# A change to a kernel

A Trainium2 kernel in raw Bass. Each change is traced through the code before it is run; then its result is given, and at the end why.

## The inputs

From the reference program:

~~~python
kernel_name = 'mk_cond_resid_d2_seqx_r4_dc1de0'
~~~

The reference program's inputs, by name, type and shape:

~~~text
x: float32 [16, 256, 256]
cond_64: float32 [16, 64]
mask_BxS_bf1: bool [16, 256]
L0_cond_g_norm: float32 [256]
L0_cond_Wq: float32 [256, 1024]
L0_cond_Wkv: float32 [256, 128]
L0_cond_q_scale: float32 [64]
L0_cond_k_scale: float32 [64]
L0_cond_null_attn_bias: float32 [16]
L0_cond_w0: float32 [1, 256]
L0_cond_b0: float32 [256]
L0_cond_g0: float32 [256]
L0_cond_w1: float32 [256, 256]
L0_cond_b1: float32 [256]
L0_cond_g1: float32 [256]
L0_cond_w2: float32 [256, 16]
L0_cond_b2: float32 [16]
L0_cond_Wout: float32 [1024, 256]
L0_cond_g_out: float32 [256]
L1_cond_wt: float32 [8, 256]
L1_cond_wg: float32 [8, 64]
L1_cond_w_gate: float32 [8, 256, 128]
L1_cond_w_up: float32 [8, 256, 128]
L1_cond_w_down: float32 [8, 128, 256]
L1_cond_sw_gate: float32 [256, 256]
L1_cond_sw_up: float32 [256, 256]
L1_cond_sw_down: float32 [256, 256]
~~~

## The kernel

This version passes the check below. Parts that the changes do not touch are left out, as marked.

~~~python
from contextlib import ExitStack
import numpy as np
import concourse.bass as bass
from concourse import mybir
ALU = mybir.AluOpType
ACT = mybir.ActivationFunctionType
AX = mybir.AxisListType.X
F32 = mybir.dt.float32
BF16 = mybir.dt.bfloat16
F32R = mybir.dt.float32r
U8 = mybir.dt.uint8
U32 = mybir.dt.uint32
I32 = mybir.dt.int32
P = 128
B, N, D = 16, 256, 256
HEADS, DH = 16, 64
PAIRS = HEADS // 2
KC = D // P
E, SHARED = 8, 2
BLOCKS = E + SHARED
COND = 64
NULL_ROWS = 64
TOK = 512
TILES = TOK // P
BB = TOK // N
ROUNDS = B * N // TOK
GROUPS = 4
STEPS = 4
ALL = GROUPS * STEPS
GH = 2 * STEPS
KVN = 2 * DH + HEADS
LN_EPS = 1e-5
# ... lines 33 to 41 stand in the diff
    te.matmul(dst, a_lo, b_hi, start=False, stop=False)
    return te.matmul(dst, a_hi, b_lo, start=False, stop=stop)
class Events:
    def __init__(self, sem, per, base=0):
        self.sem, self.per, self.base = sem, per, base
    def at(self, r, c):
        return r * self.per + (c + self.base)
def need(eng, ev, r, c):
    value = ev.at(r, c)
    if isinstance(value, int) and value <= ev.base:
        return
    eng.wait_ge(ev.sem, value)
def stand(eng, waited):
    eng.sem_inc(waited, 1)
class Chain:
    def __init__(self, ev):
        self.ev, self.r, self.c = ev, 0, 0
    def start(self, r):
        self.r, self.c = r, 0
    def link(self, eng, ins):
        self.c += 1
        assert self.c <= self.ev.per
        ins.then_inc(self.ev.sem, 1)
# ... lines 65 to 73 stand in the diff
    out_t = out.rearrange("(r t p) d -> r p t d", t=TILES, p=P)
    with ExitStack() as ctx:
        def sb(name, shape, dt=F32):
            return ctx.enter_context(nc.sbuf_tensor(name, shape, dt))
        def ps(name, shape):
            return ctx.enter_context(nc.psum_tensor(name, shape, F32))
        def events(name, per, base=0):
# ... lines 81 to 88 stand in the diff
        null_bias = sb("null_bias", [P, HEADS])
        Unull = sb("Unull", [P, D])
# ... lines 91 to 93 left out
        ident = sb("ident", [P, P])
# ... lines 95 to 99 left out
        xnT = [sb(f"xnT_{part}", [P, KC, TOK], F32R) for part in ("hi", "lo")]
# ... lines 101 to 105 left out
        T_SIZE = 2 * GH * (N + 1 + P + 1)
        work = sb("work", [P, T_SIZE])
# ... lines 108 to 114 stand in the diff
              for i in range(2)]
        T0 = [work[:, 2 * GH * (N + 1) + i * GH * (P + 1):2 * GH * (N + 1) + (i + 1) * GH * (P + 1)]
# ... lines 117 to 131 left out
        kss = sb("kss", [P, TILES])
        rk = sb("rk", [P, TILES])
# ... lines 134 to 144 stand in the diff
        lgx = sb("lgx", [P, TILES])
        lgc = sb("lgc", [P, TILES, E])
# ... lines 147 to 153 left out
        oh1 = sb("oh1", [P, TILES, E])
        oh2 = sb("oh2", [P, TILES, E])
# ... lines 156 to 173 stand in the diff
        pst = misc[:, 8:20].rearrange("p (t s) -> p t s", t=2)
        pmv = misc[:, 20:24].rearrange("p (t s) -> p t s", t=2)
# ... lines 176 to 190 left out
        Wq_in = qs[:, 0:KC, :]
        wprod = qs[:, KC:2 * KC, :].rearrange("p c (h d) -> p (c h) d", h=HEADS)
        Wkvn_in = work[:, 4096:4096 + KC * KVN].rearrange("p (c k) -> p c k", c=KC)
        psS = ps("psS", [P, 2, 512])
# ... lines 195 to 202 stand in the diff
        pre_v = events("pre_v", 0)
        pre_p = events("pre_p", 0)
# ... lines 205 to 216 stand in the diff
        mk_done = events("mk_done", 1)
        kss_done = events("kss_done", 1)
# ... lines 219 to 227 left out
        pn_done = events("pn_done", GROUPS)
# ... lines 229 to 235 stand in the diff
        ysum = events("ysum", TILES, 1)
        vchain = {n: Chain(events("v_" + n, k)) for n, k in
# ... lines 238 to 241 left out
        sq_done = events("sq_done", TILES)
# ... lines 243 to 246 left out
        x1T_a = events("x1T_a", 1)
        lex_done = events("lex_done", 1)
        wT_done = events("wT_done", 1)
# ... lines 250 to 255 left out
        hw_done = events("hw_done", E, 1)
# ... lines 257 to 267 left out
        x1T_ps = events("x1T_ps", 2)
# ... lines 269 to 275 stand in the diff
        PRE_SMALL = 16 * 12
# ... lines 277 to 280 left out
        def _(sp):
            sp.sem_inc(wscr_in.sem, wscr_in.base)
            sp.sem_inc(out_in.sem, out_in.base)
            sp.dma_start(rows_b, rows[0:5, :].rearrange("n d -> (n d)").rearrange("(a m) -> a m", a=1)
                         .to_broadcast([P, 5 * D])).then_inc(ld_small.sem, 16)
            sp.dma_start(gout[:], rows[5:6, :].to_broadcast([P, D])).then_inc(ld_small.sem, 16)
            sp.dma_start(smalls_b[:, 0:224], smalls.to_broadcast([P, 224])).then_inc(ld_small.sem, 16)
            sp.dma_start(w1s, w1).then_inc(ld_small.sem, 16)
            sp.dma_start(w2s, w2).then_inc(ld_small.sem, 16)
            sp.dma_start(vnull[0:DH, :], condR[1:2, :].rearrange("a d -> d a")).then_inc(ld_small.sem, 16)
            sp.dma_start(vnull[DH:P, :], condR[1:2, :].rearrange("a d -> d a")).then_inc(ld_small.sem, 16)
            sp.dma_start(gn, gnorm).then_inc(ld_small.sem, 16)
            sp.dma_start(condTs, condT).then_inc(ld_small.sem, 16)
            sp.dma_start(wgTs, wgT).then_inc(ld_small.sem, 16)
            sp.dma_start(Wt[:], wt).then_inc(ld_small.sem, 16)
            sp.dma_start(Wkvn_in[:, :, 0:2 * DH], wkv).then_inc(ld_small.sem, 16)
            def load_norm_x(r):
                need(sp, xn_done, r - 1, TILES)
                stand(sp, waited_sp)
                sp.dma_start(xin[:], x_t[r]).then_inc(xin_in.sem, 16)
            def load_round(r):
                need(sp, mk_done, r - 1, 1)
                stand(sp, waited_sp)
                sp.dma_start(mask8[:], mask[:, bass.ds(r * TOK, TOK)]).then_inc(mask_in.sem, 16)
# ... lines 305 to 311 stand in the diff
                stand(sp, waited_sp)
                sp.dma_start(wscr.ap(), WT[:]).then_inc(wscr_in.sem, 16)
                sp.wait_ge(wscr_in.sem, wscr_in.at(m, 16))
                for e in range(E):
                    if e >= WB_RING:
                        need(sp, hw_done, m, e - WB_RING + 1)
# ... lines 318 to 330 stand in the diff
            sp.wait_ge(pre_d.sem, 16)
            sp.dma_start(bscr2.ap().rearrange("p h j -> h p j"),
                         bass.AP(tensor=bscr, offset=P - 1, ap=[[2 * N, HEADS], [-1, P], [1, N]])) \
# ... lines 334 to 348 stand in the diff
        @block.gpsimd
        def _(pool):
            pool.sem_inc(hw_done.sem, hw_done.base)
            pool.memset(ident[:], 0.0).then_inc(pre_p.sem, 1)
            pool.memset(neghalf[:], -0.5).then_inc(pre_p.sem, 1)
            pool.iota(posi[:], pattern=[[-P, 2]], base=N - 1, channel_multiplier=-1).then_inc(pre_p.sem, 1)
            pool.iota(iota8i[:], pattern=[[1, E]], base=0, channel_multiplier=0).then_inc(pre_p.sem, 1)
# ... lines 356 to 360 left out
            pool.tensor_tensor(nrs, nss, neghalf[:, 0:1], ALU.pow).then_inc(pre_p.sem, 1)
# ... lines 362 to 367 stand in the diff
            def attention(r, moe, following):
                need(pool, kss_done, r, 1)
                pool.tensor_tensor(rk[:], kss[:], neghalf[:, 0:TILES], ALU.pow).then_inc(rk_done.sem, 1)
# ... lines 371 to 391 stand in the diff
                    norm_x(following)
            def weigh(m, k):
# ... lines 394 to 400 stand in the diff
            with pool.Fori(1, ROUNDS - 1) as r:
# ... lines 402 to 406 left out
        def _(act):
            for k, v in enumerate((V_SILU0, V_SILU1)):
                act.wait_ge(pre_v.sem, v)
                act.activation(pe, ph, ACT.Exp, scale=-1.0).then_inc(pre_a.sem, 1)
            def attention(r, moe):
                need(act, xnT_ps, r, 1)
                act.activation(xnT[0][:, 0, :], psT[:, 0, :], ACT.Copy).then_inc(xnT_a.sem, 1)
# ... lines 414 to 422 left out
                for t in range(TILES):
                    if t == 1:
                        need(act, kdT_ps, r, 1)
                        act.activation(KB[0:DH, :, 0, :], psO[0:DH, :].rearrange("p (b j) -> p b j", b=BB),
# ... lines 427 to 441 stand in the diff
                    need(act, qT_ps, r, 2 * t + 1)
# ... lines 443 to 455 stand in the diff
                sl = g % 2
# ... lines 457 to 466 left out
            def turned(r, n):
                need(act, pt1_ps, r, n + 1)
                need(act, pv_ps, r, n - 1)
                act.activation(PT[n % 2][:, :, P:3 * P], psT[:, 0, :].rearrange("p (h c) -> p h c", h=2),
# ... lines 471 to 484 stand in the diff
                act.activation(leaky[k % 2][:], psG[:], ACT.Relu, scale=(1 - LEAKY) / LEAKY) \
                    .then_inc(relu_done.sem, 1)
# ... lines 487 to 495 left out
        def _(dve):
            for ev in (leaky_done, h_done, ysum):
                dve.sem_inc(ev.sem, ev.base)
            count = [0]
            def pre(ins):
                count[0] += 1
                ins.then_inc(pre_v.sem, 1)
                dve.wait_ge(pre_v.sem, count[0])
                return count[0]
# ... lines 505 to 564 left out
            n = pre(dve.tensor_copy(relbuf[:, 0:N], psO[0:HEADS, 0:N]))
# ... lines 566 to 572 stand in the diff
                                      None, ALU.mult))
            pre(dve.tensor_tensor(wprod, Wq_in.rearrange("p c (h d) -> p (c h) d", h=HEADS),
                                  knull.unsqueeze(1).to_broadcast([P, KC * HEADS, DH]), ALU.mult))
            pre(dve.tensor_reduce(wnull, wprod, AX, ALU.add))
            pre(dve.tensor_copy(Wkvn_in[:, :, 2 * DH:], wnull.rearrange("p (c h) -> p c h", c=KC)))
            for src, cols in ((Wkvn_in, slice(0, KVN)), (Wq_in, slice(KVN, KVN + HEADS * DH))):
# ... lines 579 to 585 stand in the diff
                ch = vchain["ln1"]
# ... lines 587 to 591 left out
                stand(dve, waited)
# ... lines 593 to 596 left out
                dve.tensor_scalar(ve[:], mv[:, :, 1], LN_EPS, None, ALU.add).then_inc(ln_var.sem, 1)
            def norm_x(r):
                need(dve, rstd_done, r, 1)
                for t in range(TILES):
                    dve.tensor_scalar(xn[:, t, :], xin[:, t, :], mv[:, t, 0:1], rstd[:, t:t + 1],
                                      ALU.subtract, ALU.mult).then_inc(xn_done.sem, 1)
            def attention(r, moe, following):
                need(dve, xnT_ps, r, 2)
                dve.tensor_copy(xnT[0][:, 1, :], psT[:, 1, :]).then_inc(xnT_v.sem, 1)
                for c, ev in ((0, xnT_a), (1, xnT_v)):
                    need(dve, ev, r, 1)
                    dve.tensor_tensor(xnT[1][:, c, :], psT[:, c, :], xnT[0][:, c, :].bitcast(F32),
                                      ALU.subtract).then_inc(xnT_v.sem, 1)
# ... lines 610 to 617 stand in the diff
                ch.link(dve, dve.tensor_tensor(ksq[:], kvs[:, :, 0:DH], kvs[:, :, 0:DH], ALU.mult))
                ch.link(dve, dve.tensor_reduce(kss[:], ksq[:], AX, ALU.add))
# ... lines 620 to 624 left out
                for i in range(2):
                    ins = dve.tensor_tensor(kd[:, :, i, :], kn[:], qk_scale[:].unsqueeze(1)
# ... lines 627 to 630 left out
                for t in range(TILES):
                    if t == 1:
# ... lines 633 to 640 stand in the diff
                    if t >= 1:
# ... lines 642 to 646 left out
                ch.link(dve, dve.tensor_tensor(null_s[:], null_s[:], null_bias[:].unsqueeze(1)
# ... lines 648 to 668 stand in the diff
                        turned(r, n - LAG)
# ... lines 670 to 679 left out
                stand(dve, waited)
# ... lines 681 to 684 left out
                dve.tensor_scalar(ve2[:], mv2[:, :, 1], LN_EPS, None, ALU.add).then_inc(y_var.sem, 1)
# ... lines 686 to 722 left out
            def scores(r, g, s):
# ... lines 724 to 734 left out
                stand(dve, waited)
# ... lines 736 to 755 left out
            def router(m):
                ch = vchain["router"]
                ch.start(m)
# ... lines 759 to 765 stand in the diff
                dve.tensor_tensor(lgc[:], lg[:], lgx[:].unsqueeze(2).to_broadcast([P, TILES, E]),
                                  ALU.subtract).then_inc(lg_done.sem, 1)
# ... lines 768 to 772 left out
                stand(dve, waited)
# ... lines 774 to 776 left out
                stand(dve, waited)
# ... lines 778 to 790 left out
                ch.link(dve, dve.tensor_tensor(wsel[:], oh1[:], score[:], ALU.mult))
# ... lines 792 to 808 stand in the diff
            with dve.Fori(1, ROUNDS - 1) as r:
# ... lines 810 to 825 stand in the diff
                .then_inc(pre_t.sem, 1)
            for layer in range(2):
                te.wait_ge(pre_v.sem, (V_ACT0, V_ACT1)[layer])
                for t in range(2):
                    for c in range(KC):
                        mm = te.transpose(psS[:, layer, c * N + t * P:c * N + (t + 1) * P],
                                          ph[:, t, c * P:(c + 1) * P], ident[:])
                mm.then_inc(pre_t.sem, 1)
                te.wait_ge(pre_v.sem, (V_HT0, V_HT1)[layer])
                w, n = ((w1s, D), (w2s, HEADS))[layer]
                for t in range(2):
                    for c in range(KC):
                        mm = te.matmul(psT[:, layer, t * n:(t + 1) * n], phT[:, c, t * P:(t + 1) * P],
                                       w[:, c, :], start=(c == 0), stop=(c == KC - 1))
                mm.then_inc(pre_t.sem, 1)
            te.wait_ge(pre_v.sem, V_REL)
# ... lines 842 to 850 stand in the diff
            def attention(r, moe):
                need(te, xn_done, r, TILES)
                for c in range(KC):
                    for t in range(TILES):
                        mm = te.transpose(psT[:, c, t * P:(t + 1) * P], xn[:, t, c * P:(c + 1) * P], ident[:])
                    mm.then_inc(xnT_ps.sem, 1)
# ... lines 857 to 860 left out
                for t in range(TILES):
                    for c in range(KC):
                        mm = products(te, psT[:, t // 2, (t % 2) * 2 * P:(t % 2 + 1) * 2 * P],
                                      [part[:, c, t * P:(t + 1) * P] for part in xnT],
                                      [part[:, c, 0:2 * P] for part in Wqkv], c == 0, c == KC - 1)
                    if t % 2 == 1:
                        mm.then_inc(kv_ps.sem, 1)
# ... lines 868 to 870 left out
                for t in range(TILES):
                    if t == 1:
                        need(te, kvs_done, r, 2)
                        need(te, kd_done, r, 1)
                        for tt in range(TILES):
                            mm = te.transpose(psO[:, tt * P:(tt + 1) * P],
                                              kd[:, tt, :, :].rearrange("p a d -> p (a d)"), ident[:])
# ... lines 878 to 896 stand in the diff
                    need(te, qn_done, r, t + 1)
                    if n >= 4:
                        need(te, qT_a if half == 0 else qT_v, r, t - 1)
                    for q in range(4):
# ... lines 901 to 908 stand in the diff
                need(te, kb_v, r, 1)
                need(te, mk_done, r, 1)
# ... lines 911 to 918 stand in the diff
                        value(r, n - LAG - 1)
# ... lines 920 to 923 left out
                for t in range(TILES):
                    dst = psS[:, t // 2, (t % 2) * D:(t % 2 + 1) * D]
                    for p in range(PAIRS):
# ... lines 927 to 934 stand in the diff
                q0 = bb * N
# ... lines 936 to 944 left out
            def turn(r, n):
# ... lines 946 to 949 left out
                for i in range(2):
                    for j in range(2):
                        mm = te.transpose(psT[:, 0, (2 * i + j) * P:(2 * i + j + 1) * P],
                                          T1[sl][:, 2 * s + i, j * P:(j + 1) * P], ident[:])
                mm.then_inc(pt1_ps.sem, 1)
# ... lines 955 to 957 left out
                for i in range(2):
                    mm = te.transpose(psT[:, 1, i * P:(i + 1) * P], T0[sl][:, 2 * s + i, 0:P], ident[:])
                if s == STEPS - 1:
                    te.transpose(psT[0:GH, 1, 2 * P:3 * P], T0[sl][:, :, P], ident[:])
                    mm = te.transpose(psT[0:GH, 1, 3 * P:4 * P], T1[sl][:, :, N], ident[:])
                mm.then_inc(pt0_ps.sem, 1)
            def value(r, n):
# ... lines 965 to 971 left out
                for i in range(2):
                    mm = te.matmul(psO[i * DH:(i + 1) * DH, P:N], kvs[:, 2 * bb + 1, DH:2 * DH],
                                   PT[n % 2][:, i, N:N + P], start=False, stop=True)
                mm.then_inc(pv_ps.sem, 1)
# ... lines 976 to 1020 stand in the diff
            m = ROUNDS - 1
            turn_x1(m)
# ... lines 1023 to 1030 stand in the diff
    a = {k: np.asarray(v) for k, v in a.items()}
    def chunks(w):
# ... lines 1033 to 1039 stand in the diff
        "condT": cond.T,
        "condR": cond,
        "mask": a["mask_BxS_bf1"].reshape(1, B * N).view(np.uint8),
# ... lines 1043 to 1050 stand in the diff
        "gnorm": a["L0_cond_g_norm"].reshape(KC, P).T,
        "rows": np.stack([a["L0_cond_w0"][0], a["L0_cond_b0"], a["L0_cond_g0"], a["L0_cond_b1"],
# ... lines 1053 to 1068 left out
~~~

## The check

Each version is built for the chip and then run in the instruction-level simulator with its race detector on. The run must end, and the outputs must be finite and agree with the reference within bounds. A version can fail by a data race, a semaphore race, a deadlock, NaN or inf, wrong values, a read of memory that it has not written, or a refusal by the build. The simulator fills memory that was never written with NaN and refuses most reads of bytes that still belong to an earlier tile. The race detector takes semaphore waits and drains, with what follows from them, as order. Queue order serves between TensorE's matmuls and transposes, except in the row-tile case below; on another engine it does not order a compute instruction's write after an earlier compute instruction's read, whatever the distance. It also counts as data races, when nothing orders them, two engines on one PSUM bank and 32-partition quadrant, reads included; two matmuls from different row tiles of one tiling mode into one bank and quadrant; and two Pool instructions in which different Q7 cores both read or both write the same 16 partitions, the cores being counted from each operand's start partition. A wait on an engine's compute instruction covers its earlier compute instructions. Most reads of SBUF or PSUM bytes last written under another tensor's name are refused, padding included.

## Change 1, to the kernel above

~~~diff
--- before.py
+++ after.py
@@ -33,9 +33,13 @@
 BIG = 1e30
 LEAKY = 0.01
 ORDER = list(range(E, BLOCKS)) + list(range(E))
-WB_RING = 4
+WB_RING = 2
+H_RING = 3
+W_RING = 3
 LAG = 4
-AT_STEP = {0: 6, 2: 7, 16: 8, 18: 9}
+GATE_AT = {0: 5, 3: 6, 6: 7, 9: 8, 12: 9}
+UP_AT = {1: 5, 4: 6, 7: 7, 10: 8, 13: 9}
+DOWN_AT = {0: 2, 3: 3, 6: 4, 9: 5, 12: 6, 15: 7, 17: 8, 19: 9}
 def products(te, dst, a, b, start, stop):
     (a_hi, a_lo), (b_hi, b_lo) = a, b
     te.matmul(dst, a_hi, b_hi, start=start, stop=False)
@@ -65,9 +69,10 @@
         eng.wait_ge(self.ev.sem, self.ev.at(self.r, self.c))
     def end(self):
         assert self.c == self.ev.per, (self.c, self.ev.per)
-def attention_moe(nc, x, condT, condR, mask, wq, wkv, wout, wgate, wup, wdown, wt, wgT, gnorm,
+def attention_moe(nc, x, condT, condR, mask, wq, wkv, wout, wgu, wdown, wt, wgT, gnorm,
                   rows, smalls, w1, w2, out):
     wscr = nc.dram_tensor("wscr", (E, TOK), F32, kind="Internal")
+    wexp = nc.dram_tensor("wexp", (BLOCKS, P, 2, 2, KC, P), F32, kind="Internal")
     bscr = nc.dram_tensor("bscr", (HEADS, 2 * N), F32, kind="Internal")
     bscr2 = nc.dram_tensor("bscr2", (P, HEADS, N), F32, kind="Internal")
     x_t = x.rearrange("(r t p) d -> r p t d", t=TILES, p=P)
@@ -81,8 +86,6 @@
             return Events(ctx.enter_context(nc.semaphore(name)), per, base)
         Wqkv = [sb(f"Wqkv_{part}", [P, KC, KVN + HEADS * DH], F32R) for part in ("hi", "lo")]
         Wout = sb("Wout", [P, PAIRS, D])
-        Wg = sb("Wg", [P, KC, BLOCKS, P])
-        Wu = sb("Wu", [P, KC, BLOCKS, P])
         Wd = sb("Wd", [P, BLOCKS, D])
         Wt = sb("Wt", [P, KC, E])
         bias = sb("bias", [P, HEADS, N])
@@ -108,7 +111,7 @@
         qs = work[:, 0:TILES * HEADS * DH].rearrange("p (t c) -> p t c", t=TILES)
         xn = qs[:, 0, :].rearrange("p (t d) -> p t d", t=TILES)
         yo = qs[:, 1, :].rearrange("p (t d) -> p t d", t=TILES)
-        sq = sb("sq", [P, HEADS * DH])
+        sq = work[:, 2 * GH * (N + 1):2 * GH * (N + 1) + HEADS * DH]
         qT = sb("qT", [P, PAIRS, TOK])
         null_s = sb("null_s", [P, TILES, HEADS])
         T1 = [work[:, i * GH * (N + 1):(i + 1) * GH * (N + 1)].rearrange("p (h j) -> p h j", h=GH)
@@ -134,11 +137,12 @@
         kn = sb("kn", [P, TILES, DH])
         qss = sb("qss", [P, TILES, HEADS])
         rq = sb("rq", [P, TILES, HEADS])
-        yn = sq[:].rearrange("p (t d) -> p t d", t=TILES)
+        yn = sq.rearrange("p (t d) -> p t d", t=TILES)
         x1 = sb("x1", [P, TILES, D])
-        x1T = sb("x1T", [P, KC, TOK])
+        x1T = [sb(f"x1T_{part}", [P, KC, TOK], F32R) for part in ("hi", "lo")]
+        Wgu = sb("Wgu", [P, W_RING, 2, 2, KC, P], F32R)
         leaky = [sb(f"leaky{i}", [P, TOK]) for i in range(2)]
-        H = sb("H", [P, BLOCKS, TOK])
+        H = sb("H", [P, H_RING, TOK])
         Wb = sb("Wb", [P, WB_RING, TOK])
         WT = sb("WT", [E, TOK])
         lg = sb("lg", [P, TILES, E])
@@ -156,18 +160,20 @@
         tsum = sb("tsum", [P, TILES])
         trec = sb("trec", [P, TILES])
         wsel = sb("wsel", [P, TILES, E])
+        flatq = qT[:, :, :].rearrange("p q t -> p (q t)")
         flatH = H[:, :, :].rearrange("p b t -> p (b t)")
-        rows_b = flatH[:, 0:5 * D].rearrange("p (n d) -> p n d", n=5)
-        smalls_b = flatH[:, 1280:1536]
-        w1s = flatH[:, 1536:2048].rearrange("p (c d) -> p c d", c=KC)
-        w2s = flatH[:, 2048:2080].rearrange("p (c h) -> p c h", c=KC)
-        ph = flatH[:, 2080:2592].rearrange("p (t d) -> p t d", t=2)
-        pe = flatH[:, 2592:3104].rearrange("p (t d) -> p t d", t=2)
-        phT = flatH[:, 3104:3616].rearrange("p (c n) -> p c n", c=KC)
-        vn_flat = flatH[:, 3616:3616 + PAIRS * NULL_ROWS]
+        rows_b = flatq[:, 0:5 * D].rearrange("p (n d) -> p n d", n=5)
+        smalls_b = flatq[:, 1280:1536]
+        wgu_in = flatq[:, 1536:3584].rearrange("p (s w c m) -> p s w c m", s=4, w=2, c=KC)
+        misc = flatq[:, 3584:4096]
+        w1s = flatH[:, 0:512].rearrange("p (c d) -> p c d", c=KC)
+        ph = flatH[:, 512:1024].rearrange("p (t d) -> p t d", t=2)
+        pe = flatH[:, 1024:1536].rearrange("p (t d) -> p t d", t=2)
+        phT = work[:, 4608:5120].rearrange("p (c n) -> p c n", c=KC)
+        vn_flat = work[:, 5120:5120 + PAIRS * NULL_ROWS]
         vn_cols = vn_flat.rearrange("p (q m) -> p q m", q=PAIRS)
-        relbuf = flatH[0:HEADS, 4128:4128 + 2 * N]
-        misc = flatH[:, 4640:5120]
+        relbuf = work[0:HEADS, 5632:5632 + 2 * N]
+        w2s = misc[:, 480:512].rearrange("p (c h) -> p c h", c=KC)
         vnull = misc[:, 0:1]
         gn = misc[:, 1:3]
         pos = misc[:, 3:5]
@@ -195,8 +201,7 @@
         psT = ps("psT", [P, 2, 512])
         psO = ps("psO", [P, 512])
         psG = ps("psG", [P, 512])
-        psU = ps("psU", [P, 512])
-        psY = ps("psY", [P, 512])
+        psY = ps("psY", [P, 2, 512])
         banks4 = [psS[:, 0, :], psS[:, 1, :], psT[:, 0, :], psT[:, 1, :]]
         ld_w = events("ld_w", 0)
         ld_small = events("ld_small", 0)
@@ -205,12 +210,17 @@
         pre_t = events("pre_t", 0)
         pre_a = events("pre_a", 0)
         pre_d = events("pre_d", 0)
+        wraw_in = [events(f"wraw_in{i}", 0) for i in range(4)]
+        pre_w = events("pre_w", 0)
+        parts_done = events("parts_done", 0)
+        parts_out = [events(f"parts_out{i}", 0) for i in range(W_RING)]
         xin_in = events("xin_in", 16)
         xres_in = events("xres_in", 16)
         mask_in = events("mask_in", 16)
         wscr_in = events("wscr_in", 16, 16)
         wb_in = [events(f"wb_in{i}", 16 * (E // WB_RING)) for i in range(WB_RING)]
         out_in = events("out_in", 16, 16)
+        wgu_ld = [events(f"wgu_ld{i}", 16 * len(range(i, BLOCKS, W_RING))) for i in range(W_RING)]
         ln_var = events("ln_var", 1)
         xn_done = events("xn_done", TILES)
         xnT_v = events("xnT_v", 3)
@@ -229,7 +239,7 @@
         o_done = events("o_done", GROUPS * STEPS)
         y_var = events("y_var", 1)
         x1_done = events("x1_done", TILES)
-        x1T_v = events("x1T_v", 1)
+        x1T_v = events("x1T_v", 3)
         lg_done = events("lg_done", 1)
         leaky_done = events("leaky_done", BLOCKS, 1)
         h_done = events("h_done", BLOCKS, 1)
@@ -269,7 +279,8 @@
         lg_ps = events("lg_ps", 1)
         wT_ps = events("wT_ps", 1)
         g_ps = events("g_ps", BLOCKS)
-        u_ps = events("u_ps", BLOCKS)
+        u_ps = events("u_ps", BLOCKS, W_RING)
+        h_used = events("h_used", BLOCKS - 1)
         down_ps = events("down_ps", TILES)
         waited = ctx.enter_context(nc.semaphore("waited"))
         waited_sp = ctx.enter_context(nc.semaphore("waited_sp"))
@@ -305,7 +316,13 @@
                 need(sp, x1_done, r - 1, TILES)
                 stand(sp, waited_sp)
                 sp.dma_start(xres[:], x_t[r]).then_inc(xres_in.sem, 16)
+            def load_weights(m, k):
+                need(sp, u_ps, m, k + 1 - W_RING)
+                stand(sp, waited_sp)
+                sp.dma_start(Wgu[:, k % W_RING].bitcast(F32), wexp.ap()[ORDER[k]]).then_inc(wgu_ld[k % W_RING].sem, 16)
             def experts(m):
+                for k in range(W_RING, 2 * W_RING):
+                    load_weights(m, k)
                 need(sp, hw_done, m - 1, E)
                 stand(sp, waited_sp)
                 need(sp, wT_done, m, 1)
@@ -318,13 +335,15 @@
                         stand(sp, waited_sp)
                     sp.dma_start(Wb[:, e % WB_RING, :], wscr.ap()[e:e + 1, :].to_broadcast([P, TOK])) \
                         .then_inc(wb_in[e % WB_RING].sem, 16)
+                    if 1 <= e <= BLOCKS - 2 * W_RING:
+                        load_weights(m, 2 * W_RING + e - 1)
             def store(m):
                 need(sp, ysum, m, TILES)
                 stand(sp, waited_sp)
                 sp.dma_start(out_t[m], yo).then_inc(out_in.sem, 16)
             load_norm_x(0)
             load_round(0)
-            for dst, src in ((Wq_in, wq), (Wg[:], wgate), (Wu[:], wup), (Wd[:], wdown), (Wout[:], wout)):
+            for dst, src in ((Wq_in, wq), (Wout[:], wout), (Wd[:], wdown)):
                 sp.dma_start(dst, src).then_inc(ld_w.sem, 16)
             sp.wait_ge(pre_v.sem, V_RB)
             sp.dma_start(bscr.ap(), relbuf).then_inc(pre_d.sem, 16)
@@ -334,15 +353,32 @@
                 .then_inc(pre_d.sem, 16)
             sp.wait_ge(pre_d.sem, 32)
             sp.dma_start(bias[:], bscr2.ap()).then_inc(pre_d.sem, 16)
+            for e in range(BLOCKS + W_RING):
+                if e < BLOCKS:
+                    if e >= 4:
+                        sp.wait_ge(parts_done.sem, e - 3)
+                    sp.dma_start(wgu_in[:, e % 4], wgu[e]).then_inc(wraw_in[e % 4].sem, 16)
+                if e >= W_RING:
+                    sp.wait_ge(parts_done.sem, e - W_RING + 1)
+                    sp.dma_start(wexp.ap()[e - W_RING], Wgu[:, (e - W_RING) % W_RING].bitcast(F32)) \
+                        .then_inc(parts_out[(e - W_RING) % W_RING].sem, 16)
+            for i in range(W_RING):
+                sp.wait_ge(parts_out[i].sem, 16 * len(range(i, BLOCKS, W_RING)))
             load_norm_x(1)
             with sp.Fori(1, ROUNDS - 1) as r:
+                for k in range(W_RING):
+                    load_weights(r - 1, k)
+                load_norm_x(r + 1)
                 load_round(r)
                 experts(r - 1)
-                load_norm_x(r + 1)
                 store(r - 1)
+            for k in range(W_RING):
+                load_weights(ROUNDS - 2, k)
             load_round(ROUNDS - 1)
             experts(ROUNDS - 2)
             store(ROUNDS - 2)
+            for k in range(W_RING):
+                load_weights(ROUNDS - 1, k)
             experts(ROUNDS - 1)
             store(ROUNDS - 1)
             sp.wait_ge(out_in.sem, out_in.at(ROUNDS, 0))
@@ -362,6 +398,15 @@
             for k in (V_VAR0, V_VAR1):
                 pool.wait_ge(pre_v.sem, k)
                 pool.tensor_tensor(prs, pve, neghalf[:, 0:2], ALU.pow).then_inc(pre_p.sem, 1)
+            for e in range(BLOCKS):
+                pool.wait_ge(wraw_in[e % 4].sem, 16 * (e // 4 + 1))
+                if e >= W_RING:
+                    pool.wait_ge(parts_out[e % W_RING].sem, 16 * (e // W_RING))
+                slot = Wgu[:, e % W_RING]
+                pool.tensor_copy(slot[:, 0], wgu_in[:, e % 4]).then_inc(pre_w.sem, 1)
+                pool.wait_ge(pre_w.sem, e + 1)
+                pool.tensor_tensor(slot[:, 1], wgu_in[:, e % 4], slot[:, 0].bitcast(F32), ALU.subtract) \
+                    .then_inc(parts_done.sem, 1)
             def norm_x(r):
                 need(pool, ln_var, r, 1)
                 pool.tensor_tensor(rstd[:], ve[:], neghalf[:, 0:TILES], ALU.pow).then_inc(rstd_done.sem, 1)
@@ -371,21 +416,19 @@
                 for t in range(TILES):
                     need(pool, qss_done, r, t + 1)
                     pool.tensor_tensor(rq[:, t, :], qss[:, t, :], neghalf[:], ALU.pow).then_inc(rq_done.sem, 1)
-                weighed = SHARED
+                if moe is not None:
+                    for k in range(SHARED, 5):
+                        weigh(moe, k)
                 for n in range(ALL):
                     g, st = n // STEPS, n % STEPS
                     sl, hs = g % 2, slice(2 * st, 2 * st + 2)
+                    if moe is not None and n in UP_AT:
+                        weigh(moe, UP_AT[n])
                     need(pool, rden_done, r, n + 1)
                     pool.tensor_tensor(T1[sl][:, hs, :], T1[sl][:, hs, :], rden[sl][:, 1, hs].unsqueeze(2)
                                        .to_broadcast([P, 2, N + 1]), ALU.mult)
                     pool.tensor_tensor(T0[sl][:, hs, :], T0[sl][:, hs, :], rden[sl][:, 0, hs].unsqueeze(2)
                                        .to_broadcast([P, 2, P + 1]), ALU.mult).then_inc(norm_done.sem, 1)
-                    if moe is not None and n % 2 == 1 and weighed < 8:
-                        weigh(moe, weighed)
-                        weighed += 1
-                if moe is not None:
-                    weigh(moe, 8)
-                    weigh(moe, 9)
                 need(pool, y_var, r, 1)
                 pool.tensor_tensor(rstd2[:], ve2[:], neghalf[:, 0:TILES], ALU.pow).then_inc(rstd2_done.sem, 1)
                 if following is not None:
@@ -394,7 +437,7 @@
                 e = ORDER[k]
                 need(pool, h_done, m, k + 1)
                 need(pool, wb_in[e % WB_RING], m, 16 * (e // WB_RING + 1))
-                pool.tensor_tensor(H[:, e, :], H[:, e, :], Wb[:, e % WB_RING, :], ALU.mult) \
+                pool.tensor_tensor(H[:, k % H_RING, :], H[:, k % H_RING, :], Wb[:, e % WB_RING, :], ALU.mult) \
                     .then_inc(hw_done.sem, 1)
             norm_x(0)
             attention(0, None, 1)
@@ -427,15 +470,15 @@
                                        ACT.Copy).then_inc(kb_a.sem, 1)
                     if t == 3 and moe is not None:
                         weights(moe)
+                    if moe is not None:
+                        gate(moe, t)
                     src = (psS if t % 2 == 0 else psT)[:, :, :].rearrange("p a c -> p (a c)")
                     need(act, q_ps, r, t + 1)
                     need(act, qss_done, r, t)
-                    act.activation(sq[:], src, ACT.Square).then_inc(sq_done.sem, 1)
+                    act.activation(sq, src, ACT.Square).then_inc(sq_done.sem, 1)
                     if t == 1 and moe is not None:
                         need(act, out_in, moe, 0)
                     act.activation(qs[:, t, :], src, ACT.Copy).then_inc(qs_done.sem, 1)
-                    if moe is not None:
-                        gate(moe, t)
                 if moe is not None:
                     gate(moe, 4)
                 for t in range(TILES):
@@ -443,13 +486,11 @@
                     act.activation(qT[:, 0:4, t * P:(t + 1) * P],
                                    banks4[2 * t % 4].rearrange("p (q i) -> p q i", q=4), ACT.Copy) \
                         .then_inc(qT_a.sem, 1)
-                if moe is not None:
-                    gate(moe, 5)
                 for n in range(ALL + LAG):
                     if n < ALL:
                         exps(r, n // STEPS, n % STEPS)
-                    if moe is not None and n in AT_STEP:
-                        gate(moe, AT_STEP[n])
+                    if moe is not None and n in GATE_AT:
+                        gate(moe, GATE_AT[n])
                     if n >= LAG:
                         turned(r, n - LAG)
             def exps(r, g, s):
@@ -471,14 +512,14 @@
                                ACT.Copy).then_inc(pt1_done.sem, 1)
             def route(m):
                 need(act, x1T_ps, m, 1)
-                act.activation(x1T[:, 0, :], psG[:], ACT.Copy).then_inc(x1T_a.sem, 1)
+                act.activation(x1T[0][:, 0, :], psG[:], ACT.Copy).then_inc(x1T_a.sem, 1)
             def softmax(m):
                 need(act, lg_done, m, 1)
                 act.activation(lex[:], lgc[:], ACT.Exp, scale=0.5).then_inc(lex_done.sem, 1)
             def weights(m):
                 need(act, wT_ps, m, 1)
                 need(act, wscr_in, m - 1, 16)
-                act.activation(WT[:], psY[0:E, :], ACT.Copy).then_inc(wT_done.sem, 1)
+                act.activation(WT[:], psO[0:E, :], ACT.Copy).then_inc(wT_done.sem, 1)
             def gate(m, k):
                 need(act, g_ps, m, k + 1)
                 need(act, h_done, m, max(k - 1, 0))
@@ -566,7 +607,7 @@
             assert n == V_RB, n
             dve.wait_ge(pre_t.sem, 1)
             pre(dve.tensor_copy(cond_logits[:].rearrange("p b e -> p (b e)"), psG[:, 0:B * E]))
-            dve.wait_ge(ld_w.sem, 80)
+            dve.wait_ge(ld_w.sem, 48)
             for c in range(KC):
                 pre(dve.tensor_scalar(Wq_in[:, c, :], Wq_in[:, c, :], gn[:, c:c + 1], None, ALU.mult))
                 pre(dve.tensor_scalar(Wkvn_in[:, c, 0:2 * DH], Wkvn_in[:, c, 0:2 * DH], gn[:, c:c + 1],
@@ -579,7 +620,7 @@
                 pre(dve.tensor_copy(Wqkv[0][:, :, cols], src))
                 pre(dve.tensor_tensor(Wqkv[1][:, :, cols], src, Wqkv[0][:, :, cols].bitcast(F32), ALU.subtract))
             dve.wait_ge(pre_t.sem, 7)
-            n = pre(dve.tensor_copy(Unull[0:NULL_ROWS, :], psU[0:NULL_ROWS, 0:D]))
+            n = pre(dve.tensor_copy(Unull[0:NULL_ROWS, :], psY[0:NULL_ROWS, 0, 0:D]))
             assert n == V_ALL, n
             dve.wait_ge(pre_d.sem, 48)
             def norm_stats(r):
@@ -610,8 +651,7 @@
                 need(dve, mask_in, r, 16)
                 dve.tensor_scalar(MK[0:1, :], mask8[:], -BIG, BIG, ALU.mult, ALU.add).then_inc(mk_done.sem, 1)
                 if moe is not None:
-                    need(dve, x1T_ps, moe, 2)
-                    dve.tensor_copy(x1T[:, 1, :], psU[:]).then_inc(x1T_v.sem, 1)
+                    x1_parts(moe)
                 ch = vchain["knorm"]
                 ch.start(r)
                 need(dve, kvs_done, r, 2)
@@ -633,8 +673,10 @@
                         need(dve, kdT_ps, r, 1)
                         dve.tensor_copy(KB[DH:P, :, 1, :], psO[DH:P, :].rearrange("p (b j) -> p b j", b=BB)) \
                             .then_inc(kb_v.sem, 1)
+                    if moe is not None:
+                        leak(moe, t)
                     need(dve, sq_done, r, t + 1)
-                    dve.tensor_reduce(qss[:, t, :], sq[:].rearrange("p (h d) -> p h d", h=HEADS), AX, ALU.add) \
+                    dve.tensor_reduce(qss[:, t, :], sq.rearrange("p (h d) -> p h d", h=HEADS), AX, ALU.add) \
                         .then_inc(qss_done.sem, 1)
                     if moe is not None:
                         hidden(moe, t)
@@ -648,21 +690,22 @@
                                                .to_broadcast([P, TILES, HEADS]), ALU.add))
                 ch.end()
                 if moe is not None:
+                    leak(moe, 4)
                     hidden(moe, 4)
                 for t in range(TILES):
                     need(dve, qT_ps, r, 2 * t + 2)
                     dve.tensor_copy(qT[:, 4:8, t * P:(t + 1) * P],
                                     banks4[(2 * t + 1) % 4].rearrange("p (q i) -> p q i", q=4)) \
                         .then_inc(qT_v.sem, 1)
-                if moe is not None:
-                    hidden(moe, 5)
                 for n in range(ALL + LAG + 1):
                     if n < ALL:
                         if n % STEPS == 0:
                             null_scores(r, n // STEPS)
                         scores(r, n // STEPS, n % STEPS)
-                    if moe is not None and n in AT_STEP:
-                        hidden(moe, AT_STEP[n])
+                    if moe is not None and n in GATE_AT:
+                        leak(moe, GATE_AT[n])
+                    if moe is not None and n in UP_AT:
+                        hidden(moe, UP_AT[n])
                     if 1 <= n <= ALL:
                         rdens(r, n - 1)
                     if LAG <= n < ALL + LAG:
@@ -759,7 +802,7 @@
                 need(dve, lg_ps, m, 1)
                 ch.link(dve, dve.tensor_tensor(
                     lg[:].rearrange("p (b t) e -> p b t e", b=BB),
-                    psY[:, 0:TILES * E].rearrange("p (b t e) -> p b t e", b=BB, e=E),
+                    psG[:, 0:TILES * E].rearrange("p (b t e) -> p b t e", b=BB, e=E),
                     cond_logits[:, bass.ds(m * BB, BB), :].unsqueeze(2).to_broadcast([P, BB, TILES // BB, E]),
                     ALU.add))
                 ch.link(dve, dve.tensor_reduce(lgx[:], lg[:], AX, ALU.max))
@@ -792,17 +835,27 @@
                 ch.link(dve, dve.tensor_tensor(oh2[:], wsel[:], trec[:].unsqueeze(2)
                                                .to_broadcast([P, TILES, E]), ALU.mult))
                 ch.end()
-            def hidden(m, k):
+            def x1_parts(m):
+                need(dve, x1T_ps, m, 2)
+                dve.tensor_copy(x1T[0][:, 1, :], psO[:]).then_inc(x1T_v.sem, 1)
+                for c, bank, ev in ((0, psG, x1T_a), (1, psO, x1T_v)):
+                    need(dve, ev, m, 1)
+                    dve.tensor_tensor(x1T[1][:, c, :], bank[:], x1T[0][:, c, :].bitcast(F32),
+                                      ALU.subtract).then_inc(x1T_v.sem, 1)
+            def leak(m, k):
                 need(dve, relu_done, m, k + 1)
                 dve.tensor_tensor(leaky[k % 2][:], psG[:], leaky[k % 2][:], ALU.add).then_inc(leaky_done.sem, 1)
+            def hidden(m, k):
                 need(dve, u_ps, m, k + 1)
                 need(dve, leaky_done, m, k + 1)
-                dve.scalar_tensor_tensor(H[:, ORDER[k], :], psU[:], LEAKY, leaky[k % 2][:],
+                if k >= H_RING:
+                    need(dve, h_used, m, k + 1 - H_RING)
+                dve.scalar_tensor_tensor(H[:, k % H_RING, :], psG[:], LEAKY, leaky[k % 2][:],
                                          ALU.mult, ALU.mult).then_inc(h_done.sem, 1)
             def sums(m, t):
                 need(dve, down_ps, m, t + 1)
-                dve.tensor_tensor(yo[:, t, :], x1[:, t, :], (psY, psG, psU, psY)[t][:, 0:D], ALU.add) \
-                    .then_inc(ysum.sem, 1)
+                dve.tensor_tensor(yo[:, t, :], x1[:, t, :], psY[:, t // 2, (t % 2) * D:(t % 2 + 1) * D],
+                                  ALU.add).then_inc(ysum.sem, 1)
             norm_stats(0)
             norm_x(0)
             attention(0, None, 1)
@@ -810,16 +863,17 @@
                 attention(r, r - 1, r + 1)
             attention(ROUNDS - 1, ROUNDS - 2, None)
             m = ROUNDS - 1
-            need(dve, x1T_ps, m, 2)
-            dve.tensor_copy(x1T[:, 1, :], psU[:]).then_inc(x1T_v.sem, 1)
+            x1_parts(m)
             router(m)
             for k in range(BLOCKS):
+                leak(m, k)
                 hidden(m, k)
             need(dve, out_in, m, 0)
             for t in range(TILES):
                 sums(m, t)
         @block.tensor
         def _(te):
+            te.sem_inc(u_ps.sem, u_ps.base)
             te.wait_ge(pre_v.sem, V_CX)
             te.wait_ge(pre_p.sem, 5)
             te.matmul(psG[:, 0:B * E], ones64, condx.rearrange("p b e -> p (b e)"), start=True, stop=True) \
@@ -842,9 +896,9 @@
             for t in range(2):
                 mm = te.transpose(psO[0:HEADS, t * P:(t + 1) * P], relb[:, t, :], ident[:])
             mm.then_inc(pre_t.sem, 1)
-            te.wait_ge(ld_w.sem, 80)
+            te.wait_ge(ld_w.sem, 48)
             for p in range(PAIRS):
-                mm = te.matmul(psU[0:NULL_ROWS, 0:D], vn_cols[:, p, :], Wout[:, p, :], start=(p == 0),
+                mm = te.matmul(psY[0:NULL_ROWS, 0, 0:D], vn_cols[:, p, :], Wout[:, p, :], start=(p == 0),
                                stop=(p == PAIRS - 1))
             mm.then_inc(pre_t.sem, 1)
             te.wait_ge(pre_v.sem, V_ALL)
@@ -878,19 +932,24 @@
                         mm.then_inc(kdT_ps.sem, 1)
                     if t == 3 and moe is not None:
                         turn_weights(moe)
+                        down(moe, 0)
                     if t >= 2:
                         need(te, qs_done, r, t - 1)
                     bank = psS if t % 2 == 0 else psT
                     for half in range(2):
+                        if half == 1 and moe is not None:
+                            gate(moe, t)
                         for c in range(KC):
                             mm = products(te, bank[:, half, :], [part[:, c, t * P:(t + 1) * P] for part in xnT],
                                           [part[:, c, KVN + half * 512:KVN + (half + 1) * 512] for part in Wqkv],
                                           c == 0, c == KC - 1)
                     mm.then_inc(q_ps.sem, 1)
                     if moe is not None:
-                        expert(moe, t)
+                        up(moe, t)
                 if moe is not None:
-                    expert(moe, 4)
+                    gate(moe, 4)
+                    down(moe, 1)
+                    up(moe, 4)
                 need(te, qs_done, r, TILES)
                 for n in range(2 * TILES):
                     t, half = n // 2, n % 2
@@ -901,8 +960,6 @@
                         mm = te.transpose(banks4[n % 4][:, q * P:(q + 1) * P],
                                           qs[:, t, (4 * half + q) * P:(4 * half + q + 1) * P], ident[:])
                     mm.then_inc(qT_ps.sem, 1)
-                if moe is not None:
-                    expert(moe, 5)
                 need(te, qT_a, r, TILES)
                 need(te, qT_v, r, TILES)
                 need(te, kb_a, r, 1)
@@ -911,8 +968,15 @@
                 for n in range(ALL + LAG + 1):
                     if n < ALL:
                         score(r, n // STEPS, n % STEPS)
-                    if moe is not None and n in AT_STEP:
-                        expert(moe, AT_STEP[n])
+                    if moe is not None:
+                        if n in GATE_AT:
+                            gate(moe, GATE_AT[n])
+                        if n in UP_AT:
+                            up(moe, UP_AT[n])
+                        if n in DOWN_AT:
+                            down(moe, DOWN_AT[n])
+                    if n == LAG and moe is not None:
+                        need(te, wT_done, moe, 1)
                     if LAG <= n < ALL + LAG:
                         turn(r, n - LAG)
                     if n > LAG:
@@ -927,8 +991,6 @@
                         te.matmul(dst, qT[:, p, t * P:(t + 1) * P], Wout[:, p, :], start=(p == 0), stop=False)
                     te.matmul(dst, PNT[:, t * P:(t + 1) * P], Unull[:], start=False, stop=True) \
                         .then_inc(wo_ps.sem, 1)
-                if moe is not None:
-                    down(moe)
             def score(r, g, s):
                 bb, p = g // 2, STEPS * (g % 2) + s
                 n = g * STEPS + s
@@ -976,45 +1038,52 @@
             def turn_x1(m):
                 need(te, x1_done, m, TILES)
                 need(te, ysum, m - 1, TILES)
-                for c, bank in ((0, psG), (1, psU)):
+                for c, bank in ((0, psG), (1, psO)):
                     for t in range(TILES):
                         mm = te.transpose(bank[:, t * P:(t + 1) * P], x1[:, t, c * P:(c + 1) * P], ident[:])
                     mm.then_inc(x1T_ps.sem, 1)
             def logits(m):
-                need(te, x1T_a, m, 1)
-                need(te, x1T_v, m, 1)
-                for t in range(TILES):
-                    for c in range(KC):
-                        mm = te.matmul(psY[:, t * E:(t + 1) * E], x1T[:, c, t * P:(t + 1) * P], Wt[:, c, :],
-                                       start=(c == 0), stop=(c == KC - 1))
+                need(te, x1T_v, m, 3)
+                for t in range(TILES):
+                    for i, part in enumerate(x1T):
+                        for c in range(KC):
+                            mm = te.matmul(psG[:, t * E:(t + 1) * E], part[:, c, t * P:(t + 1) * P].bitcast(F32),
+                                           Wt[:, c, :], start=(i == c == 0), stop=(i == 1 and c == KC - 1))
                 mm.then_inc(lg_ps.sem, 1)
             def turn_weights(m):
                 te.wait_ge(vchain["router"].ev.sem, vchain["router"].ev.at(m, vchain["router"].ev.per))
                 for t in range(TILES):
-                    mm = te.transpose(psY[0:E, t * P:(t + 1) * P], oh2[:, t, :], ident[:])
+                    mm = te.transpose(psO[0:E, t * P:(t + 1) * P], oh2[:, t, :], ident[:])
                 mm.then_inc(wT_ps.sem, 1)
-            def expert(m, k):
-                e = ORDER[k]
-                need(te, leaky_done, m, k)
+            def gate_up(m, k, w):
                 for c in range(KC):
-                    mm = te.matmul(psG[:], Wg[:, c, e, :], x1T[:, c, :], start=(c == 0), stop=(c == KC - 1))
-                mm.then_inc(g_ps.sem, 1)
+                    mm = products(te, psG[:], [Wgu[:, k % W_RING, part, w, c, :] for part in range(2)],
+                                  [part[:, c, :] for part in x1T], c == 0, c == KC - 1)
+                return mm
+            def gate(m, k):
+                need(te, wgu_ld[k % W_RING], m, 16 * (k // W_RING + 1))
+                if k == 0:
+                    te.wait_ge(vchain["router"].ev.sem, vchain["router"].ev.at(m, 1))
                 need(te, h_done, m, k)
-                for c in range(KC):
-                    mm = te.matmul(psU[:], Wu[:, c, e, :], x1T[:, c, :], start=(c == 0), stop=(c == KC - 1))
-                mm.then_inc(u_ps.sem, 1)
-            def down(m):
-                need(te, leaky_done, m, BLOCKS)
-                need(te, h_done, m, BLOCKS)
-                need(te, hw_done, m, E)
-                need(te, wT_done, m, 1)
-                for t in range(TILES):
-                    if t == TILES - 1:
-                        need(te, ysum, m, 1)
-                    for k, e in enumerate(ORDER):
-                        mm = te.matmul((psY, psG, psU, psY)[t][:, 0:D], H[:, e, t * P:(t + 1) * P], Wd[:, e, :],
-                                       start=(k == 0), stop=(k == BLOCKS - 1))
-                    mm.then_inc(down_ps.sem, 1)
+                gate_up(m, k, 0).then_inc(g_ps.sem, 1)
+            def up(m, k):
+                need(te, leaky_done, m, k + 1)
+                gate_up(m, k, 1).then_inc(u_ps.sem, 1)
+            def down(m, k):
+                if k < SHARED:
+                    need(te, h_done, m, k + 1)
+                else:
+                    need(te, hw_done, m, k + 1 - SHARED)
+                if k == 0:
+                    need(te, ysum, m - 1, TILES)
+                for t in range(TILES):
+                    mm = te.matmul(psY[:, t // 2, (t % 2) * D:(t % 2 + 1) * D],
+                                   H[:, k % H_RING, t * P:(t + 1) * P], Wd[:, ORDER[k], :],
+                                   start=(k == 0 and t % 2 == 0), stop=(k == BLOCKS - 1), skip_group_check=True)
+                    if k == BLOCKS - 1:
+                        mm.then_inc(down_ps.sem, 1)
+                if k < BLOCKS - 1:
+                    mm.then_inc(h_used.sem, 1)
             attention(0, None)
             with te.Fori(1, ROUNDS) as r:
                 attention(r, r - 1)
@@ -1023,8 +1092,12 @@
             logits(m)
             turn_weights(m)
             for k in range(BLOCKS):
-                expert(m, k)
-            down(m)
+                gate(m, k)
+                if k >= 2:
+                    down(m, k - 2)
+                up(m, k)
+            down(m, BLOCKS - 2)
+            down(m, BLOCKS - 1)
 def kernel(**a):
     import concourse.bacc as bacc
     from concourse.bass_utils import run_bass_kernel_spmd
@@ -1033,7 +1106,7 @@
         return w.reshape(-1, P, w.shape[-1]).transpose(1, 0, 2)
     def blocks(w, shared):
         both = np.concatenate([w, shared.reshape(D, SHARED, P).transpose(1, 0, 2)])
-        return both.reshape(BLOCKS, KC, P, P).transpose(2, 1, 0, 3)
+        return both.reshape(BLOCKS, KC, P, P).transpose(0, 2, 1, 3)
     cond = a["cond_64"]
     arrays = {
         "x": a["x"].reshape(B * N, D),
@@ -1043,8 +1116,8 @@
         "wq": chunks(a["L0_cond_Wq"]),
         "wkv": chunks(a["L0_cond_Wkv"]),
         "wout": chunks(a["L0_cond_Wout"]),
-        "wgate": blocks(a["L1_cond_w_gate"], a["L1_cond_sw_gate"]),
-        "wup": blocks(a["L1_cond_w_up"], a["L1_cond_sw_up"]),
+        "wgu": np.stack([blocks(a["L1_cond_w_gate"], a["L1_cond_sw_gate"]),
+                         blocks(a["L1_cond_w_up"], a["L1_cond_sw_up"])], 2),
         "wdown": np.concatenate([a["L1_cond_w_down"], a["L1_cond_sw_down"].reshape(SHARED, P, D)]).transpose(1, 0, 2),
         "wt": chunks(a["L1_cond_wt"].T),
         "wgT": a["L1_cond_wg"].T,
~~~

### Trace

1. Hunks in order.
- Constants: `WB_RING` 4→2, `H_RING` and `W_RING` 3, tables `GATE_AT`, `UP_AT`, `DOWN_AT`.
- One input `wgu`; DRAM scratch `wexp`.
- `Wg`, `Wu` and the separate `sq` go; `sq` becomes work 4112..5136, under `T0`. `x1T` becomes an F32R pair; `Wgu` is new; `H` has 3 slots.
- Preamble scratch moves to `qT`, `H` and `work`.
- `psU` goes, `psY` takes two banks; new semaphores.
- SP loads, stores and reloads weights; Pool forms hi/lo; `weigh` moves.
- ACT, DVE, PE: gate and up share `psG`, x1T uses `psG`/`psO`, weights use `psO`, `down` accumulates per block.
- Host layout of `wgu`.

2. Space. Per partition: -20480 (Wg, Wu), -4096 (sq), -14336 (H), -4096 (Wb), +4096 (x1T lo), +12288 (Wgu). The sum shrinks. PSUM: psS 2, psT 2, psO 1, psG 1, psY 2 = 8 banks, exactly the limit.

3. Scratch bounds. `qT` has 4096 columns: rows 0..1280, smalls ..1536, `wgu_in` ..3584, `misc` ..4096. `H` has 1536: w1s, ph, pe fill it. `work` has 6176: Wkvn_in ends at 4384, phT 4608..5120, vn 5120..5632, relbuf 5632..6144. None overlap. Is scratch in `qT` read after attention(0) overwrites it? The same attention code runs in all rounds, and formerly the scratch sat in `H`, rewritten each round, so printed per-round code relies on none of it; PE waits `V_ALL` first. Pool reads `wgu_in` before `norm_x(0)`, so `rstd_done` covers those reads before ACT writes `qT`. The relbuf DMA is covered by `dve.wait_ge(pre_d.sem, 48)`.

4. Weight splitting. Each `wgu[e]` is [P,2,KC,P], matching `wgu_in[:, e % 4]`; `wexp[e]` matches `Wgu[:, slot]`. SP e=4 waits parts_done 1, so raw slot 0 is free. At e=3 it stores block 0 after parts_done 1; Pool e=3 waits parts_out[0] at 16. At e=12 it stores block 9; final waits are 64, 48, 48. The subtraction waits `pre_w` e+1. No cycle, and no two DMAs in flight on one of these semaphores.

5. Ring reuse across rounds. `need(sp, u_ps, m, k + 1 - W_RING)` with k=0 gives 10m+1, only 8 ups of round m-1, yet slot 0 was last used by k=9. Does SP overwrite it early? Before `load_weights(m, 0)` SP ran `store(m-1)`, with `need(sp, ysum, m, TILES)`; those sums wait `down_ps`, which follows up(9) on PE. That closes it. For m=0 the base of 3 satisfies value 1. Inside a round k=3 waits one up and k=9 seven, correct; `wgu_ld[0]` takes four loads, 64.

6. `psG`. ACT copies x1T hi, then DVE takes lo after `x1T_a`; logits wait x1T_v 3. Gate 0 waits router link 1, the reader of the logits. Relu, leak (after relu_done), up (after leaky_done k+1), hidden, then gate k+1 (after h_done k+1) are a strict chain, so no bank meeting. If `router(moe)` came after `leak(moe, 0)` this would deadlock; its call is in left-out lines. No printed line places it there, and the changed loop shows no router call.

7. `psO`. kdT transposes wait kd_done, after `x1_parts` on DVE. `turn_weights` at t=3 overwrites the bank read by the KB copies: gate(2) waited h_done 2, which follows leak(1), which follows ACT gate(1); both KB copies precede those on their engines. Value products begin at n=5, after `need(te, wT_done, moe, 1)` at n=4. Closed.

8. `psY`. In each bank the start flag is set only at k=0, t even; the odd tile finds clear bits and overwrites, as the Trainium skill's PSUM page describes. All four tiles then accumulate over k=0..9. down(0) waits the previous `ysum`. Columns 0..255 and 256..511 are disjoint.

9. H ring. hidden(3) waits h_used 1 (down 0), hidden(9) waits 7 (down 6). Slots 0..2 of the next round are covered by sums waiting down_ps. Routed downs wait hw_done k-1, correct for `ORDER`.

10. Deadlock walk, middle round. In the t loop, te gate(t) needs h_done t; ACT gate(t) precedes Square(t), whose q_ps comes after gate(t) on PE without waiting for it. At t=3 down(0) precedes hidden(3)'s need. Pool weighs 2,3,4: e=2 needs hw_done 1 and SP past load 6 (up 3), both met. n=0: gate 5, down 2 (hw 1). n=1: up 5, hidden 5 with h_used 3, then rdens(0); Pool weigh 5 needs hw 2 and up 4. n=4: up 6, and weigh 6 needs load 8 issued (up 5) and hw 3. n=7: weigh 7 needs load 9 issued (up 6). n=12/13: gate 9, down 6, up 9, h_used 7. n=15, 17, 19: hw 6, 7, 8, produced at Pool n=7, 10, 13. No cycle.

11. Tail. At k=4 down(2) needs wb 0, issued after up 2; gate(6) needs load 6, after up 3; gate(9) needs load 9, after up 6 and hw 3. hidden(k) needs down(k-3), issued at k-1. It finishes.

12. `sq` over `T0`. Square waits q_ps, behind last round's transposes on PE. DVE's reduction precedes its score writes through qss_done, Pool's rq and the normalisation. `yn` is written after the output projection, later than all T0 reads; next round's Square follows turn_x1's x1_done wait. Closed.

13. Wb ring. `wb_in` per round is 64, the wait 16*(e//2+1), and reuse waits hw_done e-1. Correct; the round's first loads wait hw_done(m-1, 8).

14. Values. Products form hi·hi + lo·hi + hi·lo, weights stationary; leaky uses g in `psG` before up overwrites it. Logits use both parts bitcast to F32, so the top-2 choice keeps nearly full precision. F32R tiles loaded through an F32 bitcast hold already rounded bits; whether the builder objects to such a producer the Trainium skill does not say.

15. Weighing. No fault follows from the printed lines. The riskiest access is the reload of slot 0 at k=0, closed by SP's `need(sp, ysum, m, TILES)` in the preceding store. Remaining doubt lies in the unseen router placement and the F32R DMA producer. The forecast is a pass.

Verdict before the run: it passes the check (chance of passing: 77 in 100).

### Result

The version failed with a data race.

~~~text
PsumBankConflict: PSUM bank conflict (core 0): DVE READ(psY) and the earlier PE WRITE(psY) both use PSUM bank 6, partitions 0-31, and nothing orders them: the earlier instruction is PE instruction #4601 and engine DVE is only synchronized with PE instructions through #4600.
Prior Instruction I-4849 :  PE Matmult out=[dt.float32@psY_set+256:[[1024, 128], [1, 256]]] in=[dt.float32@Wd_set+1792:[[2560, 128], [1, 256]], dt.float32@H_set+128:[[1536, 128], [1, 128]]] start_tensor_calc=False stop_tensor_calc=True tile_size=(128, 128) tile_position=(0, 0)  update:S[down_ps]++1
Current Instruction I-3109 : DVE TensorTensor wait:S[down_ps]>=29 out=[dt.float32@work_set+1024:[[6176, 128], [1, 256]]] in=[dt.float32@x1_set:[[1024, 128], [1, 256]], dt.float32@psY_set:[[1024, 128], [1, 256]]] op=AluOpType.add  update:S[ysum]++1
~~~

## Trying a fix

The message sets DVE's read of `psY` columns 0..255, the sum of tile 0, against PE instruction #4601, the write at `psY_set+256`, tile 1 of the same bank 6. The wait is `down_ps` >= 29 = 7 * 4 + 1, so this is `sums(7, 0)` in the tail, and it covers PE only through #4600. The change put two tiles into each bank with `psY[:, t // 2, (t % 2) * D:(t % 2 + 1) * D]` but kept `need(dve, down_ps, m, t + 1)`. Disjoint columns do not help, since the conflict is per bank and quadrant. Tiles 2 and 3 have the same slip. Each sum must wait for its bank's last tile: 2, 2, 4, 4. Changing the wait in `sums` serves every caller and keeps the accumulation order.

~~~diff
--- before.py
+++ after.py
@@ -854,5 +854,5 @@
                                          ALU.mult, ALU.mult).then_inc(h_done.sem, 1)
             def sums(m, t):
-                need(dve, down_ps, m, t + 1)
+                need(dve, down_ps, m, 2 * (t // 2) + 2)
                 dve.tensor_tensor(yo[:, t, :], x1[:, t, :], psY[:, t // 2, (t % 2) * D:(t % 2 + 1) * D],
                                   ALU.add).then_inc(ysum.sem, 1)
~~~

The sums of tiles 0 and 1 now follow both last writes to bank 6, and those of tiles 2 and 3 both last writes to bank 7. The count never exceeds 4, and `down(m, BLOCKS - 1)` has no wait between its tiles, so no deadlock arises. The reported sum lies in the last round, so little code remains behind it. The remaining risk is the final comparison of values, which the first failure may have hidden. Chance of passing: 90 in 100.

The patched version passed the check.

The pass confirms that these waits order each sum behind both tiles of its bank; the patched version was not run on a chip. The patch cures the fault and adds no more order than the shared banks need. It gives up the overlap of sums 0 and 2 with the matmuls of tiles 1 and 3. That the wait in `sums` serves every caller rests partly on left-out lines.

## Why change 1 failed

The deciding rule is in the check and in the Trainium skill's PSUM page: two engines may not use one bank and 32-partition quadrant unordered, even at disjoint columns.

The old kernel put tiles 0, 1 and 2 in separate banks; tile 3 reused `psY` only after `need(te, ysum, m, 1)`.

If the accesses overlap on a chip, the page gives `PSUM_COLLISION` and mostly wrong read data; the harm is real, though not run there.

The trace in hindsight. Step 8 missed the fault by omission. It checked the start flags and the previous `ysum`, then wrote "Columns 0..255 and 256..511 are disjoint." Disjoint columns protect the sums, not the bank. The step never put the `sums` hunk beside the per-tile increments, and step 5 used "those sums wait `down_ps`" only for ring reuse.

Following the tail past the last `down` would have shown it: `down(m, BLOCKS - 1)` raises `down_ps` after t=0 and still issues t=1 into the same bank, while DVE, past `need(dve, out_in, m, 0)`, needs only that first count. Step 11 stopped at `hidden(k)` and "It finishes." Step 15 accordingly named the wrong riskiest access, and its sentence "No fault follows from the printed lines." is false: the `sums` and `down` hunks are both printed. Its two doubts, router placement and the F32R producer, are answered by the patched version's pass of the check, build included, since the patch changes neither; that says nothing about a run on a chip.

To carry over. When a change packs several output tiles into one PSUM bank, check that each access by another engine is ordered, by a wait on one side or the other, against every matmul into that bank and quadrant, not just against those into its own tile's columns.
